# A change to a kernel

A Trainium2 kernel in raw Bass. Each change is traced through the code before it is run; then its result is given, and at the end why.

## The inputs

From the reference program:

~~~python
kernel_name = 'mk_recurrent_d2_jaxref_r8_5c15aa'
~~~

The reference program's inputs, by name, type and shape:

~~~text
L0_attn_hidden_states: float32 [8, 256, 256]
L0_attn_qkv_w: float32 [6144, 256]
L0_attn_out_w: float32 [256, 2048]
L0_attn_gate_w: float32 [2048, 256]
L0_attn_norm_w: float32 [2048]
L0_ffn_weight: int8 [256, 256]
L0_ffn_w_scale: float32 [256, 1]
L0_ffn_bias: float32 [256]
L1_attn_Wq: float32 [256, 256]
L1_attn_bq: float32 [256]
L1_attn_Wk: float32 [256, 256]
L1_attn_bk: float32 [256]
L1_attn_Wv: float32 [256, 256]
L1_attn_bv: float32 [256]
L1_attn_Wo: float32 [256, 256]
L1_attn_bo: float32 [256]
L1_ffn_expert_bias: float32 [8]
L1_ffn_gate_w: float32 [8, 256]
L1_ffn_w1: float32 [8, 128, 256]
L1_ffn_w2: float32 [8, 256, 128]
L1_ffn_w3: float32 [8, 128, 256]
L1_ffn_sw1: float32 [128, 256]
L1_ffn_sw2: float32 [256, 128]
L1_ffn_sw3: float32 [128, 256]
~~~

## The kernel

This version passes the check below. Parts that the changes do not touch are left out, as marked.

~~~python
from contextlib import ExitStack
import concourse.bass as bass
from concourse import mybir
ALU = mybir.AluOpType
ACT = mybir.ActivationFunctionType
AX = mybir.AxisListType
F32 = mybir.dt.float32
F32R = mybir.dt.float32r
F16 = mybir.dt.float16
BF16 = mybir.dt.bfloat16
I8 = mybir.dt.int8
I32 = mybir.dt.int32
U32 = mybir.dt.uint32
P = 128
BATCHES, SEQ, HID = 8, 256, 256
TOK = BATCHES * SEQ
TILES = TOK // P
CH = HID // P
HEADS0, D0 = 32, 64
PAIRS = HEADS0 // 2
GROUP = 512
GROUPS = TOK // GROUP
GT = GROUP // P
COLS = 4 * P
WROW = CH * COLS + HID + 1
STEPS = PAIRS * GROUPS
BODY = 2 * GROUPS
ROUND = 12582912.0
EARLY = BATCHES // 2
HEADS1, D1 = 16, 16
EXPERTS = 8
EX = EXPERTS + 1
EG = 3
BT = SEQ // P
UNITS = BT * (EX // EG)
QKVR = 3 * HID + EXPERTS
def wait(eng, sem, value):
    if isinstance(value, int) and value <= 0:
        return
    eng.wait_ge(sem, value)
# ... lines 41 to 44 left out
def build(nc, x_d, w0_d, ffn_w_d, ffn_sc_d, ffn_b_d, wqkv1_d, wo1_d, bq_d, bk_d, bv_d, bo_d,
          ebias_d, w13_d, w2_d, out_d):
    with ExitStack() as keep:
        def ksb(name, shape, dt):
            return keep.enter_context(nc.sbuf_tensor(name, shape, dt))
        bank = [keep.enter_context(nc.psum_tensor(f"bank{i}", [P, 512], F32)) for i in range(8)]
# ... lines 51 to 55 left out
        ones = ksb("ones", [P, 1], F32)
        xn1 = ksb("xn1", [P, BT, HID], F32)
        wqkv = ksb("wqkv", [P, CH, QKVR], F32)
        wqkv_in = keep.enter_context(nc.semaphore("wqkv_in"))
        with ExitStack() as layer0:
            def sb(name, shape, dt):
                return layer0.enter_context(nc.sbuf_tensor(name, shape, dt))
            ssq = sb("ssq", [P, TOK], F32)
            xn_hi = sb("xn_hi", [P, CH, TOK], F32R)
            xn_lo = sb("xn_lo", [P, CH, TOK], F32R)
            decay = sb("decay", [P, HEADS0, 2 * P], F32)
            mv = sb("mv", [P, TILES, 2], F32)
            rstd = sb("rstd", [P, TILES], F32)
            wb = sb("wb", [P, CH, HID], BF16)
            w_sc = sb("w_sc", [P, HID], F32)
            bias = sb("bias", [P, HID], F32)
            stage = [sb(f"w_stage{i}", [P, WROW], F32) for i in range(2)]
            w0_in = [layer0.enter_context(nc.semaphore(f"w0_in{i}")) for i in range(2)]
            w_hi = sb("w_hi", [P, 2, CH, COLS], F32R)
            w_lo = sb("w_lo", [P, 2, CH, COLS], F32R)
            half = sb("half", [P, TILES], F32)
            x_last_in = layer0.enter_context(nc.semaphore("x_last_in"))
# ... lines 78 to 94 stand in the diff
            return ctx.enter_context(nc.sbuf_tensor(name, shape, dt))
        def sem(name):
            return ctx.enter_context(nc.semaphore(name))
        xn = sb("xn", [P, 8, HID], F32)
# ... lines 99 to 105 left out
        w_in = sem("ffn_w_in")
# ... lines 107 to 122 left out
        NB = EARLY
        MORE = 4
# ... lines 125 to 206 left out
        def _(act):
            act.wait_ge(dist_ready, 2)
            for b in range(NB):
                ahead = HEADS0 - MORE * (NB - 1)
# ... lines 211 to 223 left out
        def _(pe):
# ... lines 225 to 232 left out
            pe.wait_ge(lo_done, GROUP // SEQ)
            pe.wait_ge(w_split, 1)
            for what in range(2):
                for c in range(CH):
                    cols = slice(what * P, (what + 1) * P)
                    for a, b in ((w_hi, xn_hi), (w_hi, xn_lo), (w_lo, xn_hi)):
# ... lines 239 to 247 stand in the diff
            return ctx.enter_context(nc.sbuf_tensor(name, shape, dt))
        def sem(name):
            return ctx.enter_context(nc.semaphore(name))
        wo = [sb(f"wo{i}", [P, HID], F32) for i in range(2)]
        wo_hi = [sb(f"wo_hi{i}", [P, HID], F32R) for i in range(2)]
        wo_lo = [sb(f"wo_lo{i}", [P, HID], F32R) for i in range(2)]
        q = sb("q", [P, GROUP], F32)
        k = sb("k", [P, GROUP], F32)
        q_hi = sb("q_hi", [P, GROUP], F32R)
        q_lo = sb("q_lo", [P, GROUP], F32R)
# ... lines 258 to 264 stand in the diff
        gated_lo = sb("gated_lo", [P, 2, GROUP], F32R)
        sq = sb("sq", [P, GROUP], F32)
        xn = sb("xn_late", [P, GT, HID], F32)
        stats = sb("stats_late", [P, GT, 6], F32)
        var = sb("var_late", [P, GT], F32)
        ms_first = sb("ms_first", [P, BT], F32)
# ... lines 271 to 277 left out
        q16 = sb("q16", [P, BT, HID], BF16)
        qT = sb("qT", [P, CH, SEQ], BF16)
        z = xq
        z16 = sb("z16", [P, BT, HID], F16)
# ... lines 282 to 288 stand in the diff
        tables_masked = sem("tables_masked")
        xn_done = sem("xn_late_done")
        xT_done = sem("xT_late_done")
        x_high = sem("x_high")
        x_low = sem("x_low")
# ... lines 294 to 297 left out
        scored = sem("scored")
        decayed = sem("decayed")
        attended = sem("attended")
        squared = sem("squared")
        ssq_added = sem("ssq_added")
        gated_done = sem("gated_done")
# ... lines 304 to 308 left out
        ms_first_done = sem("ms_first_done")
# ... lines 310 to 313 left out
        out_done = sem("out_done")
        int8_step = sem("int8_step")
        q_turned = sem("q_turned")
        linear_done = sem("linear_done")
        z_tanh = sem("z_tanh")
# ... lines 319 to 327 stand in the diff
            return slice(h * D0, (h + 1) * D0)
        def sequence(tensor, b):
            return tensor[:, 2 * b:2 * b + 2] if isinstance(b, int) else tensor[:, bass.ds(2 * b, 2)]
        @block.sync
        def _(sp):
            def load(pair, i):
                wait(sp, w_split, pair - 1)
                wait(sp, wo_ready, pair - 1)
                sp.dma_start(stage[i][:], w0_d[pair]).then_inc(w_in[i], 16)
# ... lines 337 to 340 left out
        def _(pool):
            def split(pair, i):
                pool.wait_ge(w_hi_done, pair + 1)
                wide = stage[i][:, 0:CH * COLS].rearrange("p (c n) -> p c n", c=CH)
                for cols, done in ((slice(2 * P, 3 * P), v_split), (slice(0, 2 * P), None),
                                   (slice(3 * P, 4 * P), w_split)):
                    part = pool.tensor_tensor(w_lo[:, i, :, cols], wide[:, :, cols],
# ... lines 348 to 350 left out
            def split_out_weights(pair, i):
                pool.wait_ge(wo_high, pair + 1)
                pool.tensor_tensor(wo_lo[i][:], wo[i][:], wo_hi[i][:].bitcast(F32), ALU.subtract)\
                    .then_inc(wo_split, 1)
            def split_gated(t, s):
                pool.wait_ge(gated_high, t + 1)
                pool.tensor_tensor(gated_lo[:, s % 2, :], gated[:], gated_hi[:, s % 2, :].bitcast(F32),
                                   ALU.subtract).then_inc(gated_split, 1)
            def add_squares(t, s):
                pool.wait_ge(squared, t + 1)
                g = s // 2
                wait(pool, ssq_added, t)
                pool.tensor_tensor(ssq[:, g * GROUP:(g + 1) * GROUP], ssq[:, g * GROUP:(g + 1) * GROUP],
# ... lines 364 to 379 stand in the diff
                pool.wait_ge(branch_first_done, 1)
                pool.tensor_tensor(x[:, 0:BT, :], x[:, 0:BT, :], xn[:, 0:BT, :], ALU.add).then_inc(x1_first_done, 1)
                pool.wait_ge(moment_step, 2 * GT + 2 + 2 * BT)
                pool.tensor_tensor(rstd[:, 0:BT], var[:, 0:BT], half[:, 0:BT], ALU.pow).then_inc(rstd_first_done, 1)
            pool.wait_ge(moment_step, 2 * GT + 1)
            pool.tensor_tensor(rstd[:, TILES - GT:TILES], var[:], half[:, 0:GT], ALU.pow).then_inc(rstd_late, 1)
            pool.memset(acc[:, TILES // 2:TILES, :], 0.0).then_inc(sums_cleared, 1)
            heads = decay[:, HEADS0 // 2:HEADS0, 0:P]
            pool.affine_select(out=heads, in_=heads, compare_op=ALU.is_ge, fill=0.0, base=0,
                               pattern=[[0, HEADS0 // 2], [1, P]], channel_multiplier=-1).then_inc(tables_masked, 1)
            steps(0)
# ... lines 391 to 430 stand in the diff
            def high_out_weights(pair, i, turn):
                act.wait_ge(wo_ready, pair + 1)
                wait(act, out_done, 2 * (BODY * turn - 1 + i))
                act.activation(wo_hi[i][:], wo[i][:], ACT.Copy).then_inc(wo_high, 1)
            def high_gated(t, s):
                act.wait_ge(gated_done, t + 1)
                wait(act, out_done, 2 * t - 2)
                act.activation(gated_hi[:, s % 2, :], gated[:], ACT.Copy).then_inc(gated_high, 1)
            def square(t, s):
                act.wait_ge(attended, t + 1)
                wait(act, ssq_added, t)
                act.activation(sq[:], bank[4][:], ACT.Square).then_inc(squared, 1)
            def tanh_z(b):
                act.wait_ge(int8_step, LINKS * b + 12)
                act.activation(thz[:], z16[:], ACT.Tanh, scale=0.5).then_inc(z_tanh, 1)
            def steps(it, last=False):
# ... lines 447 to 470 stand in the diff
                wait(dve, wo_split, pair - 1)
                dve.wait_ge(w_in[i], 16 * (turn + 1))
                dve.tensor_scalar(wo[i][:], stage[i][:, CH * COLS:CH * COLS + HID],
                                  stage[i][:, WROW - 1:WROW], 0.5, ALU.mult, ALU.mult).then_inc(wo_ready, 1)
# ... lines 475 to 482 stand in the diff
                wait(dve, scored, 4 * n)
                dve.tensor_tensor(q_lo[:], q[:], q_hi[:].bitcast(F32), ALU.subtract).then_inc(q_low, 1)
            def low_keys(n):
                dve.wait_ge(k_high, n + 1)
                wait(dve, scored, 4 * n)
# ... lines 488 to 503 stand in the diff
                    dve.wait_ge(int8_step, k + n)
                if s == 0:
                    dve.tensor_copy(mean_now[:], sequence(mv, b)[:, :, 0]).then_inc(int8_step, 1)
                    dve.tensor_copy(rstd_now[:], sequence(rstd, b)).then_inc(int8_step, 1)
                if s == 1:
# ... lines 509 to 512 left out
                    last.then_inc(int8_step, 1)
                if s == 2:
# ... lines 515 to 521 left out
                    dve.reciprocal(in_inv[:], in_sc[:]).then_inc(int8_step, 1)
                if s == 3:
# ... lines 524 to 527 left out
                    last.then_inc(int8_step, 1)
                    link(7)
                    dve.tensor_scalar(xq[:], xq[:], ROUND + 127.0, ROUND - 128.0, ALU.min, ALU.max)\
                        .then_inc(int8_step, 1)
# ... lines 532 to 548 stand in the diff
                    dve.tensor_tensor(sequence(g16, b), z16[:], sg16, ALU.mult)
            def int8_bias(b):
                dve.wait_ge(int8_step, LINKS * b + 11)
                for m in range(BT):
                    last = dve.tensor_tensor(z16[:, m, :], z[:, m, :], bias[:], ALU.add)
                last.then_inc(int8_step, 1)
            def last_moments():
                dve.wait_ge(x_last_in, 16)
                for m in range(GT):
                    dve.bn_stats(stats[:, m, :], x[:, TILES - GT + m, :]).then_inc(moment_step, 1)
# ... lines 559 to 564 left out
            def centre(s):
# ... lines 566 to 568 left out
                for m in range(GT):
                    t = 2 * EARLY + GT * s + m
                    last = dve.tensor_scalar(xn[:, m, :], x[:, t, :], mv[:, t, 0:1], rstd[:, t:t + 1],
                                             ALU.subtract, ALU.mult)
# ... lines 573 to 579 stand in the diff
                dve.wait_ge(rms_first_done, 1)
                for m in range(BT):
                    last = dve.scalar_tensor_tensor(xn[:, m, :], acc[:, m, :], rms_first[:, m:m + 1], g16[:, m, :],
                                                    ALU.mult, ALU.mult)
                last.then_inc(branch_first_done, 1)
            def first_moments():
# ... lines 586 to 591 left out
                dve.wait_ge(moment_step, 2 * GT + 1 + 2 * BT)
                dve.tensor_scalar(var[:, 0:BT], mv[:, 0:BT, 1], 1e-5, None, ALU.add).then_inc(moment_step, 1)
            def first_centre():
                dve.wait_ge(rstd_first_done, 1)
                for m in range(BT):
                    dve.tensor_scalar(xn1[:, m, :], x[:, m, :], mv[:, m, 0:1], rstd[:, m:m + 1],
                                      ALU.subtract, ALU.mult)
# ... lines 599 to 644 stand in the diff
            out_weights(1, 1, 0)
            last_moments()
            low_queries(0)
            low_keys(0)
            steps(0)
# ... lines 650 to 661 stand in the diff
                for c in range(CH):
                    for a, b in ((w_hi, xn_hi), (w_hi, xn_lo), (w_lo, xn_hi)):
# ... lines 664 to 733 stand in the diff
                    for tile in range(2):
                        for h in range(2):
                            r = slice(D0 * h, D0 * (h + 1))
                            cols = aw[:, 2 * b + h, 0:2 * P] if tile == 0 else aw[:, 2 * b + h, 2 * P:3 * P]
                            out = bank[4][r, b * SEQ + tile * P:(b + 1) * SEQ]
                            last = pe.matmul(out, v[:, s // 2 % 2, 2 * b + tile, s % 2, r], cols,
                                             start=(tile == 0), stop=(tile == 1))
                last.then_inc(attended, 1)
# ... lines 742 to 814 stand in the diff
def score_bank(n):
    return 1 + (1 if n == SLOTS - 1 else n % 3)
def score_bank_before(n):
    return {0: -4, 1: -1, 2: -2, SLOTS - 1: SLOTS - 3}.get(n, n - 3)
def layer_one(nc, bank, x, xn, acc, g16, ident, identb, ones, wqkv, wqkv_in, wo_d, bq_d, bk_d, bv_d, bo_d,
              ebias_d, w13_d, w2_d, out_d):
    ctx = ExitStack()
    def sb(name, shape, dt):
        return ctx.enter_context(nc.sbuf_tensor(name, shape, dt))
    def sem(name):
        return ctx.enter_context(nc.semaphore(name))
    GE = EG * P
    HH = HEADS1 // 2
    ms = sb("ms", [P, TILES], F32)
    half = sb("half1", [P, TILES], F32)
# ... lines 830 to 834 left out
    with nc.sbuf_tensor("w13", [P, EX // EG, CH, 2, GE], F32) as w13:
# ... lines 836 to 881 left out
    first = sb("first", [P, BT, EXPERTS], F32)
# ... lines 883 to 886 left out
    th = sb("th1", [P, GE], F32)
# ... lines 888 to 895 left out
    w_in = sem("w1_in")
# ... lines 897 to 918 left out
    v_proj = sem("v_proj")
# ... lines 920 to 925 left out
    scored = sem("scored1")
# ... lines 927 to 958 left out
        body(0, first=True)
# ... lines 960 to 986 left out
    def _(pool):
# ... lines 988 to 1038 left out
        def add(b):
# ... lines 1040 to 1043 left out
        def body(b, first=False, last=False):
# ... lines 1045 to 1064 left out
    def _(dve):
        dve.memset(one[:], 1.0).then_inc(once, 1)
        def constants():
# ... lines 1068 to 1072 left out
            dve.tensor_scalar(par[:, 0:1], row_i[:, 0:1], -0.25, 0.25, ALU.mult, ALU.add).then_inc(consts, 1)
            dve.tensor_copy(numberf[:], number[:]).then_inc(consts, 1)
            dve.wait_ge(w_in, 64)
            dve.wait_ge(consts, 9)
            for m in range(2):
                dve.tensor_scalar(bqm[:, m, :], bq[:], par[:, m:m + 1], None, ALU.mult).then_inc(once, 1)
            dve.wait_ge(once, 5)
        def split_qkv():
            dve.wait_ge(wqkv_high, 1)
# ... lines 1082 to 1088 stand in the diff
            wait(dve, x1_done, b - 1)
            for m in range(BT):
                last = dve.scalar_tensor_tensor(branch[:, m, :], sequence(acc, b)[:, m, :], rms_now[:, m:m + 1],
                                                sequence(g16, b)[:, m, :], ALU.mult, ALU.mult)
# ... lines 1093 to 1115 left out
        def queries(b, c):
            dve.wait_ge(qk_proj, 2 * b + c + 1)
            for m in range(2):
                last = dve.tensor_scalar(qm[:, m, c, :], bank[7][:, 0:SEQ], par[:, m:m + 1],
                                         bqm[:, m, c:c + 1], ALU.mult, ALU.add)
            last.then_inc(q_done, 1)
        def values(b, t):
            src = bank[6 * t]
            dve.wait_ge(v_proj, 2 * b + t + 1)
            wait(dve, v_late_done, b)
            for m in range(2):
                dve.tensor_tensor(vm[:, t, 0:HH // 2, m, m * D1:(m + 1) * D1],
                                  src[:, 0:HH * D1].rearrange("p (q m d) -> p q m d", q=HH // 2, m=2)[:, :, m, :],
                                  bv[:, 0:HH * D1].rearrange("p (q m d) -> p q m d", q=HH // 2, m=2)[:, :, m, :],
                                  ALU.add)
            dve.tensor_copy(v_late[:, t].rearrange("p h d -> p (h d)"), src[:, HH * D1:HID]).then_inc(v_read, 1)
# ... lines 1132 to 1167 left out
        def gate(b):
            dve.wait_ge(thy_done, b + 1)
            dve.scalar_tensor_tensor(gy[:], thy[:], 1.0, bank[6][:], ALU.add, ALU.mult).then_inc(gy_done, 1)
# ... lines 1171 to 1229 left out
        def body(b, first=False, last=False):
# ... lines 1231 to 1283 left out
        def high_x(b):
            act.wait_ge(xT_done, b + 1)
            act.activation(xh[:].rearrange("p c n -> p (c n)"), bank[0][:], ACT.Copy).then_inc(hi_done, 1)
        def keys(b, c):
            act.wait_ge(q_done, 2 * b + c + 1)
            act.activation(kT[:, c, :], bank[7][:, SEQ:2 * SEQ], ACT.Identity, bias=bk[:, c:c + 1])\
                .then_inc(k_done, 1)
# ... lines 1291 to 1329 left out
        def gate(b):
            act.wait_ge(y_done, b + 1)
            act.activation(thy[:], bank[6][:], ACT.Tanh, scale=0.5).then_inc(thy_done, 1)
# ... lines 1333 to 1346 left out
        def body(b, first=False, last=False):
# ... lines 1348 to 1379 left out
        def turn_x(b):
            wait(pe, xn_done, BT * b)
            wait(pe, s1_done, b - 1)
            for m in range(BT):
                for c in range(CH):
                    last = pe.transpose(bank[0][:, c * SEQ + m * P:c * SEQ + (m + 1) * P],
                                        xn[:, m, c * P:(c + 1) * P], ident[:])
            last.then_inc(xT_done, 1)
# ... lines 1388 to 1410 left out
        def scores(b, n):
            if n % HH == 0:
                pe.wait_ge(q_done, 2 * b + n // HH + 1)
                pe.wait_ge(k_done, 2 * b + n // HH + 1)
            wait(pe, exp_done, SLOTS * b + score_bank_before(n) + 1)
            h = ORDER[n]
            c, r = h // HH, slice(32 * (h % HH // 2), 32 * (h % HH // 2) + 32)
            out = bank[score_bank(n)]
            pe.matmul(out[:, 0:2 * P], qm[r, h % 2, c, P:SEQ], kT[r, c, :], start=True, stop=False)
            pe.matmul(out[:, 2 * P:3 * P], qm[r, h % 2, c, 0:P], kT[r, c, 0:P], start=False, stop=False)
            pe.matmul(out[:, P:3 * P], identb[:], causal[:], start=False, stop=True).then_inc(scored, 1)
# ... lines 1422 to 1515 left out
        def body(b, first=False, last=False):
# ... lines 1517 to 1558 left out
    def rows(name):
        v = a[name].reshape(1, -1)
        return np.broadcast_to(v, (P, v.shape[1]))
    heads = a["L0_attn_qkv_w"].reshape(PAIRS, 2, 3, D0, HID).transpose(0, 2, 1, 3, 4).reshape(PAIRS, 3 * P, HID)
    gates = a["L0_attn_gate_w"].reshape(PAIRS, P, HID)
# ... lines 1564 to 1597 left out
~~~

## The check

Each version is built for the chip and then run in the instruction-level simulator with its race detector on. The run must end, and the outputs must be finite and agree with the reference within bounds. A version can fail by a data race, a semaphore race, a deadlock, NaN or inf, wrong values, a read of memory that it has not written, or a refusal by the build. The simulator fills memory that was never written with NaN and refuses most reads of bytes that still belong to an earlier tile. The race detector takes semaphore waits and drains, with what follows from them, as order. Queue order serves between TensorE's matmuls and transposes, except in the row-tile case below; on another engine it does not order a compute instruction's write after an earlier compute instruction's read, whatever the distance. It also counts as data races, when nothing orders them, two engines on one PSUM bank and 32-partition quadrant, reads included; two matmuls from different row tiles of one tiling mode into one bank and quadrant; and two Pool instructions in which different Q7 cores both read or both write the same 16 partitions, the cores being counted from each operand's start partition. A wait on an engine's compute instruction covers its earlier compute instructions. Most reads of SBUF or PSUM bytes last written under another tensor's name are refused, padding included.

## Change 1, to the kernel above

~~~diff
--- before.py
+++ after.py
@@ -78,17 +78,18 @@
             w_hi_done = layer0.enter_context(nc.semaphore("w_hi_done"))
             w_split = layer0.enter_context(nc.semaphore("w_split"))
             v_split = layer0.enter_context(nc.semaphore("v_split"))
-            projected = layer0.enter_context(nc.semaphore("projected"))
+            q_proj = layer0.enter_context(nc.semaphore("q_proj"))
+            k_proj = layer0.enter_context(nc.semaphore("k_proj"))
             normalise(nc, bank, x, ident, identb, ones, xn_hi, xn_lo, decay, ssq, acc, mv, rstd, wb, w_sc, bias,
-                      stage, w0_in, w_hi, w_lo, w_hi_done, w_split, v_split, projected, half, x_last_in, wqkv, wqkv_in,
+                      stage, w0_in, w_hi, w_lo, w_hi_done, w_split, v_split, q_proj, k_proj, half, x_last_in, wqkv, wqkv_in,
                       x_d, w0_d, ffn_w_d, ffn_sc_d, ffn_b_d, wqkv1_d)
             linear_attention(nc, bank, ident, identb, ones, xn1, xn_hi, xn_lo, decay, acc, ssq, x, g16, mv, rstd,
-                             wb, w_sc, bias, stage, w0_in, w_hi, w_lo, w_hi_done, w_split, v_split, projected, half,
+                             wb, w_sc, bias, stage, w0_in, w_hi, w_lo, w_hi_done, w_split, v_split, q_proj, k_proj, half,
                              x_last_in, w0_d)
         layer_one(nc, bank, x, xn1, acc, g16, ident, identb, ones, wqkv, wqkv_in, wo1_d, bq_d, bk_d, bv_d, bo_d,
                   ebias_d, w13_d, w2_d, out_d)
 def normalise(nc, bank, x, ident, identb, ones, xn_hi, xn_lo, decay, ssq, acc, mv, rstd, wb, w_sc, bias,
-              stage, w0_in, w_hi, w_lo, w_hi_done, w_split, v_split, projected, half, x_last_in, wqkv, wqkv_in,
+              stage, w0_in, w_hi, w_lo, w_hi_done, w_split, v_split, q_proj, k_proj, half, x_last_in, wqkv, wqkv_in,
               x_d, w0_d, ffn_w_d, ffn_sc_d, ffn_b_d, wqkv1_d):
     with ExitStack() as ctx:
         def sb(name, shape, dt):
@@ -239,9 +240,9 @@
                         last = pe.matmul(bank[what][:], a[:, 0, c, cols], b[:, c, 0:GROUP],
                                          start=(c == 0 and a is w_hi and b is xn_hi),
                                          stop=(c == CH - 1 and a is w_lo))
-                last.then_inc(projected, 1)
+                last.then_inc(k_proj if what else q_proj, 1)
 def linear_attention(nc, bank, ident, identb, ones, xn1, xn_hi, xn_lo, decay, acc, ssq, x, g16, mv, rstd,
-                     wb, w_sc, bias, stage, w_in, w_hi, w_lo, w_hi_done, w_split, v_split, projected, half,
+                     wb, w_sc, bias, stage, w_in, w_hi, w_lo, w_hi_done, w_split, v_split, q_proj, k_proj, half,
                      x_last_in, w0_d):
     with ExitStack() as ctx:
         def sb(name, shape, dt):
@@ -258,7 +259,7 @@
         k_hi = sb("k_hi", [P, GROUP], F32R)
         k_lo = sb("k_lo", [P, GROUP], F32R)
         v = sb("v", [P, 2, GT, 2, P], F32)
-        th = sb("th", [P, GROUP], F32)
+        th = sb("th", [P, 2, GROUP], F32)
         aw = sb("aw", [P, 4, 3 * P], F32)
         gated = sb("gated", [P, GROUP], F32)
         gated_hi = sb("gated_hi", [P, 2, GROUP], F32R)
@@ -282,7 +283,12 @@
         thz = z
         sg16 = xn[:, 2, :].bitcast(F16).rearrange("p (t n) -> p t n", t=BT)
         wo_ready = sem("wo_ready")
-        activated = sem("activated")
+        q_act = sem("q_act")
+        k_act = sem("k_act")
+        v_proj = sem("v_proj")
+        v_act = sem("v_act")
+        g_proj = sem("g_proj")
+        g_act = sem("g_act")
         moment_step = sem("moment_step")
         rstd_late = sem("rstd_late")
         sums_cleared = sem("sums_cleared")
@@ -319,9 +325,7 @@
         acc_done = sem("acc_done")
         block = ctx.enter_context(nc.Block())
         LINKS = 13
-        def count(n, s, what):
-            kinds = ("q", "k", "gate") if s % 2 else ("q", "k", "v0", "v1", "gate")
-            return 4 * n + s % 2 + kinds.index(what) + 1
+        SCORE = (2, 3, 6, 7)
         def late(it, s):
             return isinstance(it, int) and it == 0 and s < (BATCHES - EARLY) // 2
         def rows(h):
@@ -364,16 +368,16 @@
                                    sq[:], ALU.add).then_inc(ssq_added, 1)
             def steps(it, last=False):
                 for s in range(BODY):
+                    t = it * BODY + s
                     if s >= BODY - 2 and not last:
                         split(2 * it + 2 + s % 2, s % 2)
+                    if s or not isinstance(it, int) or it:
+                        split_gated(t - 1, s + 1)
+                        add_squares(t - 1, (s - 1) % BODY)
+                    if s in (1, 2):
+                        split_out_weights(2 * it + s - 1, s - 1)
                     if last and s == BODY - 1:
                         first_sequence()
-                        split_gated(it * BODY + s, s)
-                    add_squares(it * BODY + s, s)
-                    if not (last and s == BODY - 1):
-                        split_gated(it * BODY + s, s)
-                    if s < 2:
-                        split_out_weights(2 * it + s, s)
             def first_sequence():
                 pool.wait_ge(ms_first_done, 1)
                 pool.tensor_tensor(rms_first[:], ms_first[:], half[:, 0:BT], ALU.pow).then_inc(rms_first_done, 1)
@@ -391,40 +395,40 @@
             with pool.Fori(1, STEPS // BODY - 1) as it:
                 steps(it)
             steps(STEPS // BODY - 1, True)
+            split_gated(STEPS - 1, BODY - 1)
+            add_squares(STEPS - 1, BODY - 1)
         @block.scalar
         def _(act):
-            def silu(n, s, what, src, dst):
-                act.wait_ge(projected, count(n, s, what))
-                act.activation(dst, src, ACT.Silu).then_inc(activated, 1)
             def high_x(i):
                 act.wait_ge(xT_done, i + 1)
                 act.activation(xn_hi[:, :, (EARLY + i) * SEQ:(EARLY + i + 1) * SEQ],
-                               bank[7][:].rearrange("p (c n) -> p c n", c=CH), ACT.Copy).then_inc(x_high, 1)
-            def qkv(n, s):
+                               bank[5][:].rearrange("p (c n) -> p c n", c=CH), ACT.Copy).then_inc(x_high, 1)
+            def queries(n):
+                act.wait_ge(q_proj, n + 1)
                 wait(act, q_low, n)
-                silu(n, s, "q", bank[0][:], q[:])
-                act.wait_ge(activated, count(n, s, "q"))
+                act.activation(q[:], bank[0][:], ACT.Silu).then_inc(q_act, 1)
+                act.wait_ge(q_act, n + 1)
                 wait(act, scored, 4 * n)
                 act.activation(q_hi[:], q[:], ACT.Copy).then_inc(q_high, 1)
-                if isinstance(n, int) and 0 < n and late(0, n - 1):
-                    high_x(2 * (n - 1))
+            def keys(n):
+                act.wait_ge(k_proj, n + 1)
                 wait(act, k_low, n)
-                silu(n, s, "k", bank[1][:], k[:])
-                act.wait_ge(activated, count(n, s, "k"))
+                act.activation(k[:], bank[1][:], ACT.Silu).then_inc(k_act, 1)
+                act.wait_ge(k_act, n + 1)
                 act.activation(k_hi[:], k[:], ACT.Copy).then_inc(k_high, 1)
-                if s % 2 == 0:
-                    for i in range(2):
-                        out = v[:, s // 2 % 2, 2 * i:2 * i + 2].rearrange("p t i n -> p (t i n)")
-                        silu(n, s, f"v{i}", bank[7 - 7 * i][:], out)
-                if isinstance(n, int) and 0 < n and late(0, n - 1):
-                    high_x(2 * (n - 1) + 1)
             def gate(n, s):
-                act.wait_ge(projected, count(n, s, "gate"))
-                wait(act, gated_done, n)
-                act.activation(th[:], bank[1][:], ACT.Tanh, scale=0.5).then_inc(activated, 1)
+                act.wait_ge(g_proj, n + 1)
+                wait(act, gated_done, n - 1)
+                act.activation(th[:, s % 2], bank[0][:], ACT.Tanh, scale=0.5).then_inc(g_act, 1)
+            def values(n, s):
+                for i in range(2):
+                    act.wait_ge(v_proj, n + i + 1)
+                    wait(act, attended, n - 2)
+                    out = v[:, s // 2 % 2, 2 * i:2 * i + 2].rearrange("p t i n -> p (t i n)")
+                    act.activation(out, bank[1 - i][:], ACT.Silu).then_inc(v_act, 1)
             def high_weights(pair, i, turn):
                 if not (isinstance(pair, int) and pair < 2):
-                    act.wait_ge(projected, count(BODY * turn - 2 + i, i, "gate"))
+                    act.wait_ge(g_proj, BODY * turn - 1 + i)
                 act.wait_ge(w_in[i], 16 * (turn + 1))
                 act.activation(w_hi[:, i], stage[i][:, 0:CH * COLS].rearrange("p (c n) -> p c n", c=CH),
                                ACT.Copy).then_inc(w_hi_done, 1)
@@ -447,24 +451,37 @@
                 for s in range(BODY):
                     t = it * BODY + s
                     more = not (last and s == BODY - 1)
-                    if s == 7:
-                        tanh_z(it)
+                    if s in (1, 2):
+                        high_out_weights(2 * it + s - 1, s - 1, it)
                     if s >= BODY - 2 and not last:
                         high_weights(2 * it + 2 + s % 2, s % 2, it + 1)
+                    if s or not isinstance(it, int) or it:
+                        square(t - 1, s + 1)
+                        high_gated(t - 1, s + 1)
                     if more:
-                        qkv(t + 1, s + 1)
-                    square(t, s)
+                        queries(t + 1)
+                    if late(it, s):
+                        high_x(2 * s)
+                    if more:
+                        keys(t + 1)
+                    if s == BODY - 1:
+                        tanh_z(it)
                     if more:
                         gate(t + 1, s + 1)
-                    high_gated(t, s)
-                    if s < 2:
-                        high_out_weights(2 * it + s, s, it)
-            qkv(0, 0)
+                    if late(it, s):
+                        high_x(2 * s + 1)
+                    if more and s % 2:
+                        values(t + 1, s + 1)
+            queries(0)
+            keys(0)
             gate(0, 0)
+            values(0, 0)
             steps(0)
             with act.Fori(1, STEPS // BODY - 1) as it:
                 steps(it)
             steps(STEPS // BODY - 1, True)
+            square(STEPS - 1, BODY - 1)
+            high_gated(STEPS - 1, BODY - 1)
         @block.vector
         def _(dve):
             def out_weights(pair, i, turn):
@@ -475,8 +492,9 @@
             def decays(t, j, pair):
                 dve.wait_ge(scored, 4 * t + j + 1)
                 head = 2 * pair + j % 2
-                dve.tensor_tensor(aw[:, j, 0:2 * P], bank[2 + j % 2][:, 0:2 * P], decay[:, head, :], ALU.mult)
-                dve.tensor_tensor(aw[:, j, 2 * P:3 * P], bank[2 + j % 2][:, 2 * P:3 * P],
+                wait(dve, attended, t)
+                dve.tensor_tensor(aw[:, j, 0:2 * P], bank[SCORE[j]][:, 0:2 * P], decay[:, head, :], ALU.mult)
+                dve.tensor_tensor(aw[:, j, 2 * P:3 * P], bank[SCORE[j]][:, 2 * P:3 * P],
                                   decay[:, head, 0:P], ALU.mult).then_inc(decayed, 1)
             def low_queries(n):
                 dve.wait_ge(q_high, n + 1)
@@ -488,16 +506,16 @@
                 dve.tensor_tensor(k_lo[:], k[:], k_hi[:].bitcast(F32), ALU.subtract).then_inc(k_low, 1)
             def gates(t, s):
                 dve.wait_ge(squared, t + 1)
-                dve.wait_ge(activated, count(t, s, "gate"))
+                dve.wait_ge(g_act, t + 1)
                 wait(dve, gated_split, t)
-                dve.scalar_tensor_tensor(gated[:], th[:], 1.0, bank[4][:], ALU.add, ALU.mult)\
+                dve.scalar_tensor_tensor(gated[:], th[:, s % 2], 1.0, bank[4][:], ALU.add, ALU.mult)\
                     .then_inc(gated_done, 1)
             def accumulate(t, s, u):
                 dve.wait_ge(out_done, 2 * t + u + 1)
                 wait(dve, acc_done, 2 * t + u - 1)
-                m = GT * (s % BODY // 2) + 2 * u
+                m = GT * (s // 2) + 2 * u
                 part = acc[:, m:m + 2, :].rearrange("p t n -> p (t n)")
-                dve.tensor_tensor(part, bank[5 + u][:], part, ALU.add).then_inc(acc_done, 1)
+                dve.tensor_tensor(part, bank[5][:], part, ALU.add).then_inc(acc_done, 1)
             def int8_layer(b, s):
                 k = LINKS * b
                 def link(n):
@@ -532,17 +550,17 @@
                 if s == 4:
                     link(8)
                     dve.tensor_scalar(q16[:], xq[:], -ROUND, None, ALU.add).then_inc(int8_step, 1)
-                if s == 5:
+                if s == 6:
                     dve.wait_ge(q_turned, b + 1)
-                    dve.tensor_copy(qT[:], bank[7][:, 0:HID].bitcast(BF16).rearrange("p (c n) -> p c n", c=CH))\
+                    dve.tensor_copy(qT[:], bank[5][:, 0:HID].bitcast(BF16).rearrange("p (c n) -> p c n", c=CH))\
                         .then_inc(int8_step, 1)
-                if s == 6:
+                if s == 7:
                     dve.wait_ge(linear_done, b + 1)
                     for m in range(BT):
-                        last = dve.scalar_tensor_tensor(z[:, m, :], bank[7][:, m * HID:(m + 1) * HID],
+                        last = dve.scalar_tensor_tensor(z[:, m, :], bank[5][:, m * HID:(m + 1) * HID],
                                                         in_sc[:, m:m + 1], w_sc[:], ALU.mult, ALU.mult)
                     last.then_inc(int8_step, 1)
-                if s == 7:
+                if s == 8:
                     dve.wait_ge(z_tanh, b + 1)
                     dve.tensor_scalar(sg16, thz[:], 0.5, 0.5, ALU.mult, ALU.add).then_inc(int8_step, 1)
                     link(13)
@@ -573,7 +591,7 @@
                 last.then_inc(xn_done, 1)
             def first_squares():
                 dve.wait_ge(squares_summed, BT)
-                dve.tensor_scalar(ms_first[:], bank[7][:, 0:BT], 1.0 / (HEADS0 * D0), 1e-5, ALU.mult, ALU.add)\
+                dve.tensor_scalar(ms_first[:], bank[1][:, 0:BT], 1.0 / (HEADS0 * D0), 1e-5, ALU.mult, ALU.add)\
                     .then_inc(ms_first_done, 1)
             def first_branch():
                 dve.wait_ge(acc_done, 2 * (STEPS - BODY + 2))
@@ -599,46 +617,50 @@
             def low_x(i):
                 dve.wait_ge(x_high, i + 1)
                 c = slice((EARLY + i) * SEQ, (EARLY + i + 1) * SEQ)
-                dve.tensor_tensor(xn_lo[:, :, c], bank[7][:].rearrange("p (c n) -> p c n", c=CH),
+                dve.tensor_tensor(xn_lo[:, :, c], bank[5][:].rearrange("p (c n) -> p c n", c=CH),
                                   xn_hi[:, :, c].bitcast(F32), ALU.subtract).then_inc(x_low, 1)
             def steps(it, last=False):
                 for s in range(BODY):
                     t = it * BODY + s
+                    first = isinstance(it, int) and it == 0
+                    more = not (last and s == BODY - 1)
                     if late(it, s):
                         centre(s)
-                    if isinstance(it, int) and it == 0 and s == BODY // 2:
+                    if first and s == BODY // 2:
                         dve.wait_ge(sums_cleared, 1)
                         dve.wait_ge(tables_masked, 1)
-                    if last and s == BODY - 1:
+                    if not more:
                         first_squares()
+                    if s or not first:
+                        gates(t - 1, s + 1)
+                    if s in (6, 7):
+                        int8_layer(it, s)
+                    if s == 7:
+                        int8_bias(it)
                     for j in range(4):
-                        if j == 2 and s == 6:
-                            int8_layer(it, s)
                         decays(t, j, 2 * it + s % 2)
-                    if not (last and s == BODY - 1):
-                        low_queries(t + 1)
-                    if s == 6:
-                        int8_bias(it)
                     if late(it, s):
                         low_x(2 * s)
+                    if more:
+                        low_queries(t + 1)
+                    if s < 5:
+                        int8_layer(it, s)
+                    if s >= 2 or not first:
+                        accumulate(t - 2, (s - 2) % BODY, 0)
+                    if more:
+                        low_keys(t + 1)
+                    if not more:
+                        first_branch()
                     if s == BODY - 1 and not last:
                         out_weights(2 * it + 2, 0, it + 1)
-                    if s not in (5, 6):
-                        int8_layer(it, s)
-                    if not (last and s == BODY - 1):
-                        low_keys(t + 1)
-                    if last and s == BODY - 1:
-                        first_branch()
-                    for u in range(2):
-                        if s or not isinstance(it, int) or it:
-                            accumulate(t - 1, s + BODY - 1, u)
-                    if last and s == BODY - 1:
+                    if s >= 2 or not first:
+                        accumulate(t - 2, (s - 2) % BODY, 1)
+                    if not more:
                         first_moments()
-                    if s == 5:
-                        int8_layer(it, s)
                     if late(it, s):
                         low_x(2 * s + 1)
-                    gates(t, s)
+                    if s == BODY - 1:
+                        int8_layer(it, BODY)
                     if s == BODY - 1 and not last:
                         out_weights(2 * it + 3, 1, it + 1)
             out_weights(0, 0, 0)
@@ -650,12 +672,15 @@
             with dve.Fori(1, STEPS // BODY - 1) as it:
                 steps(it)
             steps(STEPS // BODY - 1, True)
+            gates(STEPS - 1, BODY - 1)
+            for u in range(2):
+                accumulate(STEPS - 2, BODY - 2, u)
             first_centre()
             for u in range(2):
                 accumulate(STEPS - 1, BODY - 1, u)
         @block.tensor
         def _(pe):
-            def columns(n, s, what, out):
+            def columns(n, s, what, out, done):
                 i, g = s % 2, s % BODY // 2
                 toks = slice(g * GROUP, (g + 1) * GROUP)
                 cols = slice(what * P, (what + 1) * P)
@@ -664,70 +689,69 @@
                         last = pe.matmul(out, a[:, i, c, cols], b[:, c, toks],
                                          start=(c == 0 and a is w_hi and b is xn_hi),
                                          stop=(c == CH - 1 and a is w_lo))
-                last.then_inc(projected, 1)
-            def turn_x(i, t):
+                last.then_inc(done, 1)
+            def turn_x(i):
                 pe.wait_ge(xn_done, i // 2 + 1)
-                if i == 0:
-                    pe.wait_ge(activated, count(0, 0, "v0"))
-                else:
-                    pe.wait_ge(x_low, i)
-                if i == 3:
-                    pe.wait_ge(activated, count(2, 2, "v0"))
+                wait(pe, x_low, i)
                 for m in range(BT):
                     for c in range(CH):
-                        last = pe.transpose(bank[7][:, c * SEQ + m * P:c * SEQ + (m + 1) * P],
+                        last = pe.transpose(bank[5][:, c * SEQ + m * P:c * SEQ + (m + 1) * P],
                                             xn[:, BT * (i % 2) + m, c * P:(c + 1) * P], ident[:])
                 last.then_inc(xT_done, 1)
             def query(n, s, pair):
                 pe.wait_ge(w_split, pair + 1)
                 if isinstance(n, int) and EARLY <= n < BODY:
                     pe.wait_ge(x_low, 2 * (n // 2) - EARLY + 2)
-                wait(pe, activated, count(n - 1, s - 1, "q" if s % 2 == 0 else "v1"))
-                columns(n, s, 0, bank[0][:])
+                if s % 2:
+                    wait(pe, v_act, n + 1)
+                else:
+                    wait(pe, g_act, n)
+                columns(n, s, 0, bank[0][:], q_proj)
             def key(n, s):
-                wait(pe, activated, count(n - 1, s - 1, "gate"))
-                columns(n, s, 1, bank[1][:])
+                if s % 2:
+                    wait(pe, v_act, n)
+                else:
+                    wait(pe, k_act, n)
+                columns(n, s, 1, bank[1][:], k_proj)
+            def gate(n, s):
+                pe.wait_ge(q_act, n + 1)
+                columns(n, s, 3, bank[0][:], g_proj)
             def values(n, s, it):
                 for i in range(2):
                     if i:
-                        pe.wait_ge(activated, count(n, s, "q"))
+                        pe.wait_ge(g_act, n + 1)
                     else:
                         pe.wait_ge(v_split, 2 * it + 1 + (2 if s == BODY else 0))
-                        if isinstance(n, int) and 0 < n < BODY:
-                            pe.wait_ge(x_low, min(n + 1, BATCHES - EARLY))
-                        if s == BODY:
-                            pe.wait_ge(int8_step, LINKS * it + 11)
+                        pe.wait_ge(k_act, n + 1)
                     for m in range(2):
                         tile = GT * (s % BODY // 2) + 2 * i + m
                         toks = slice(tile * P, (tile + 1) * P)
                         for c in range(CH):
                             for a, b in ((xn_hi, w_hi), (xn_lo, w_hi), (xn_hi, w_lo)):
-                                last = pe.matmul(bank[7 - 7 * i][:, m * 2 * P:(m + 1) * 2 * P], a[:, c, toks],
+                                last = pe.matmul(bank[1 - i][:, m * 2 * P:(m + 1) * 2 * P], a[:, c, toks],
                                                  b[:, :, c, 2 * P:3 * P],
                                                  start=(c == 0 and a is xn_hi and b is w_hi),
                                                  stop=(c == CH - 1 and b is w_lo))
-                    last.then_inc(projected, 1)
-            def gate(n, s):
-                pe.wait_ge(activated, count(n, s, "k"))
-                columns(n, s, 3, bank[1][:])
-            def scores(t, s, b):
+                    last.then_inc(v_proj, 1)
+            def scores(t):
                 pe.wait_ge(q_low, t + 1)
                 pe.wait_ge(k_low, t + 1)
-                for h in range(2):
-                    wait(pe, decayed, 4 * t + 2 * b + h - 1)
-                at = b * SEQ
-                for o, keys, n in ((0, at, SEQ), (SEQ, at + P, P)):
-                    queries = slice(at + SEQ - n, at + SEQ)
-                    for a, m in ((k_hi, q_hi), (k_hi, q_lo), (k_lo, q_hi)):
-                        for h in range(2):
-                            part = pe.matmul(bank[2 + h][:, o:o + n], a[rows(h), keys:keys + P], m[rows(h), queries],
-                                             start=(a is k_hi and m is q_hi), stop=(a is k_lo))
-                            if o and a is k_lo:
-                                part.then_inc(scored, 1)
+                wait(pe, decayed, 4 * t)
+                for b in range(2):
+                    at = b * SEQ
+                    for o, keys, n in ((0, at, SEQ), (SEQ, at + P, P)):
+                        queries = slice(at + SEQ - n, at + SEQ)
+                        for a, m in ((k_hi, q_hi), (k_hi, q_lo), (k_lo, q_hi)):
+                            for h in range(2):
+                                part = pe.matmul(bank[SCORE[2 * b + h]][:, o:o + n], a[rows(h), keys:keys + P],
+                                                 m[rows(h), queries],
+                                                 start=(a is k_hi and m is q_hi), stop=(a is k_lo))
+                                if o and a is k_lo:
+                                    part.then_inc(scored, 1)
             def attend(t, s):
                 pe.wait_ge(decayed, 4 * t + 4)
                 if s % 2 == 0:
-                    pe.wait_ge(activated, count(t, s, "v1"))
+                    pe.wait_ge(v_act, t + 2)
                 wait(pe, gated_done, t)
                 wait(pe, squared, t)
                 for b in range(2):
@@ -742,73 +766,85 @@
             def sum_squares(m0, m1):
                 pe.wait_ge(ssq_added, STEPS - BODY + 2 * ((m1 + GT - 1) // GT))
                 for m in range(m0, m1):
-                    pe.matmul(bank[7][:, m:m + 1], ssq[:, m * P:(m + 1) * P], ones[:], start=True, stop=True)\
+                    pe.matmul(bank[1][:, m:m + 1], ssq[:, m * P:(m + 1) * P], ones[:], start=True, stop=True)\
                         .then_inc(squares_summed, 1)
             def turn_quantised(b):
                 pe.wait_ge(int8_step, LINKS * b + 9)
-                pe.wait_ge(activated, count(BODY * b + 6, 6, "v0"))
+                pe.wait_ge(acc_done, 2 * (BODY * b + 4))
                 for m in range(BT):
                     for c in range(CH):
-                        last = pe.transpose(bank[7][:].bitcast(BF16)[:, c * SEQ + m * P:c * SEQ + (m + 1) * P],
+                        last = pe.transpose(bank[5][:].bitcast(BF16)[:, c * SEQ + m * P:c * SEQ + (m + 1) * P],
                                             q16[:, m, c * P:(c + 1) * P], identb[:])
                 last.then_inc(q_turned, 1)
             def linear(b):
                 pe.wait_ge(int8_step, LINKS * b + 10)
+                pe.wait_ge(acc_done, 2 * (BODY * b + 5))
                 for m in range(BT):
                     for c in range(CH):
-                        last = pe.matmul(bank[7][:, m * HID:(m + 1) * HID], qT[:, c, m * P:(m + 1) * P],
+                        last = pe.matmul(bank[5][:, m * HID:(m + 1) * HID], qT[:, c, m * P:(m + 1) * P],
                                          wb[:, c, :], start=(c == 0), stop=(c == CH - 1))
                 last.then_inc(linear_done, 1)
-            def back(t, s, pair):
+            def back(t, s, pair, u):
                 i = s % 2
                 pe.wait_ge(gated_split, t + 1)
                 pe.wait_ge(wo_split, pair + 1)
-                for u in range(2):
-                    wait(pe, acc_done, 2 * t + u - 1)
-                    for m in range(2):
-                        toks = slice((2 * u + m) * P, (2 * u + m + 1) * P)
-                        for a, b in ((gated_hi, wo_hi), (gated_hi, wo_lo), (gated_lo, wo_hi)):
-                            last = pe.matmul(bank[5 + u][:, m * HID:(m + 1) * HID], a[:, s % 2, toks], b[i][:],
-                                             start=(a is gated_hi and b is wo_hi), stop=(a is gated_lo))
-                    last.then_inc(out_done, 1)
+                wait(pe, acc_done, 2 * t + u)
+                for m in range(2):
+                    toks = slice((2 * u + m) * P, (2 * u + m + 1) * P)
+                    for a, b in ((gated_hi, wo_hi), (gated_hi, wo_lo), (gated_lo, wo_hi)):
+                        last = pe.matmul(bank[5][:, m * HID:(m + 1) * HID], a[:, s % 2, toks], b[i][:],
+                                         start=(a is gated_hi and b is wo_hi), stop=(a is gated_lo))
+                last.then_inc(out_done, 1)
             def steps(it, last=False):
                 for s in range(BODY):
                     t = it * BODY + s
+                    first = isinstance(it, int) and it == 0
                     more = not (last and s == BODY - 1)
+                    ahead = 2 * it + (s + 1) % 2 + (2 if s == BODY - 1 else 0)
+                    behind = 2 * it + s % 2 - (2 if s < 2 else 0)
                     if not more:
-                        pe.wait_ge(int8_step, LINKS * (BATCHES - 1) + 11)
+                        pe.wait_ge(k_act, STEPS)
                         sum_squares(0, BT)
-                    scores(t, s, 0)
+                    if s or not first:
+                        attend(t - 1, s + 1)
+                    scores(t)
                     if s == 6:
+                        turn_quantised(it)
+                    if s == 7:
                         linear(it)
                     if more:
-                        query(t + 1, s + 1, 2 * it + (s + 1) % 2 + (2 if s == BODY - 1 else 0))
-                    scores(t, s, 1)
+                        query(t + 1, s + 1, ahead)
                     if late(it, s):
-                        turn_x(2 * s, t)
+                        turn_x(2 * s)
                     if more:
                         key(t + 1, s + 1)
-                    if s or not isinstance(it, int) or it:
-                        back(t - 1, s + BODY - 1, 2 * it + (s + 1) % 2 - (2 if s == 0 else 0))
+                    if s in (6, 7):
+                        pe.wait_ge(int8_step, LINKS * it + s + 4)
+                    if first and s == 2:
+                        pe.wait_ge(x_low, BATCHES - EARLY)
+                    if s >= 2 or not first:
+                        back(t - 2, s, behind, 0)
+                    if more:
+                        gate(t + 1, s + 1)
+                    if s >= 2 or not first:
+                        back(t - 2, s, behind, 1)
+                    if late(it, s):
+                        turn_x(2 * s + 1)
                     if more and s % 2:
                         values(t + 1, s + 1, it)
-                    if late(it, s):
-                        turn_x(2 * s + 1, t)
-                    if s == 5:
-                        turn_quantised(it)
-                    attend(t, s)
-                    if not more:
-                        pe.wait_ge(ms_first_done, 1)
-                        sum_squares(BT, TILES - GT)
-                    if more:
-                        gate(t + 1, s + 1)
+            gate(0, 0)
             values(0, 0, 0)
-            gate(0, 0)
             steps(0)
             with pe.Fori(1, STEPS // BODY - 1) as it:
                 steps(it)
             steps(STEPS // BODY - 1, True)
-            back(STEPS - 1, BODY - 1, PAIRS - 1)
+            pe.wait_ge(ms_first_done, 1)
+            sum_squares(BT, TILES - GT)
+            attend(STEPS - 1, BODY - 1)
+            for u in range(2):
+                back(STEPS - 2, BODY - 2, PAIRS - 2, u)
+            for u in range(2):
+                back(STEPS - 1, BODY - 1, PAIRS - 1, u)
             sum_squares(TILES - GT, TILES)
 ORDER = [4 * k + i for k in range(HEADS1 // 4) for i in (0, 2, 1, 3)]
 SLOTS = len(ORDER)
@@ -1082,7 +1118,7 @@
             dve.tensor_tensor(wqkv_lo[:, :, 0:2 * HID], wqkv[:, :, 0:2 * HID],
                               wqkv_hi[:, :, 0:2 * HID].bitcast(F32), ALU.subtract).then_inc(wqkv_split, 1)
         def squares():
-            dve.tensor_scalar(ms[:], bank[7][:, 0:TILES], 1.0 / (HEADS0 * D0), 1e-5, ALU.mult, ALU.add)\
+            dve.tensor_scalar(ms[:], bank[1][:, 0:TILES], 1.0 / (HEADS0 * D0), 1e-5, ALU.mult, ALU.add)\
                 .then_inc(ms_done, 1)
         def layer0_branch(b):
             dve.wait_ge(rms_done, b)
~~~

### Trace

1. Hunks in diff order.
 - `projected` is split into `q_proj` and `k_proj`, passed through both functions; the preamble matmuls increment one each.
 - `th` grows to `[P, 2, GROUP]`, adding 2 KiB per partition. `activated` becomes `q_act, k_act, v_act, g_act`, with new `v_proj, g_proj`. `count` goes; `SCORE = (2, 3, 6, 7)` arrives.
 - Pool `steps`: `split_gated`, `add_squares` and `split_out_weights` move one step later; a tail is added.
 - ACT: `qkv` becomes `queries`, `keys`, `values`. Gate goes to bank 0, values to banks 1 and 0, `high_x` to bank 5. `square` and `high_gated` run for t-1.
 - DVE: `decays` uses the four score banks, `gates` reads `th[:, s % 2]`, `accumulate` reads bank 5, int8 stages move by one, sums of squares come from bank 1.
 - PE: `columns` takes `done`; `attend` runs one step late, `back` two steps late, with bank 5 shared by turns, int8 and output.
 - Layer one's `squares` reads bank 1.

2. Startup semaphores. The preamble leaves `q_proj` = 1 and `k_proj` = 1. ACT `queries(0)` passes `q_proj >= 1` and raises `q_act` and `q_high` to 1. `keys(0)` does likewise for k. PE `gate(0, 0)` waits `q_act >= 1` before overwriting bank 0, then raises `g_proj` to 1. ACT `gate(0, 0)` writes `th[:, 0]` and `g_act` = 1. PE `values(0, 0, 0)` waits `k_act >= 1` for bank 1 and `g_act >= 1` for bank 0, giving `v_proj` = 2. ACT follows to `v_act` = 2. Nothing blocks here.

3. Is bank 0 or 1 overwritten while ACT reads it at s=0? `query(1, 1, 1)` waits `v_act >= 2`, the read of bank 0 by i=1. `key(1, 1)` waits `wait(pe, v_act, n)` with n=1, the read of bank 1 by i=0. At s=1, `query(2, 2, ...)` waits `g_act >= 2`, and `key(2, 2)` waits `k_act >= 2`. Each wait names the latest reader of its bank, so these closures hold for both parities.

4. Does s=0 complete? PE `scores(0)` has `q_low >= 1` and `k_low >= 1` from DVE's `low_queries(0)` and `low_keys(0)`. It makes `scored` = 4 over banks 2, 3, 6, 7. `turn_x(0)` needs `xn_done >= 1` from `centre(0)`. ACT `queries(1)` needs `q_proj >= 2` and `scored >= 4`, then `high_x(0)` gets `xT_done` = 1. DVE does four `decays`, then `low_x(0)`, so PE `turn_x(1)` can pass `x_low >= 1` on bank 5. `low_queries(1)` and `low_keys(1)` follow `q_high` and `k_high` = 2. No cycle appears in the printed waits; DVE stage 0's link body is partly left out.

5. Score banks: j=0 to 3 give 2, 3, 6, 7; head rows 0-63 use j even and rows 64-127 use j odd, so the two row tiles keep separate banks. `wait(pe, decayed, 4 * t)` covers reuse. The wait on `attended` >= t in `decays` protects `aw` from the previous attend. At s=1 this needs `attended >= 1`, raised by PE `attend` for step 0 before `scores(1)`. It closes.

6. That late attend takes parameters. At s=1, it=0 the call is `attend(t - 1, s + 1)`, that is `attend(0, 2)`. Its waits are `decayed >= 4` (met by the four decays of step 0), then, as 2 is even, `v_act >= t + 2` = 2 (met in step 2). `gated_done` and `squared` are compared with 0 and skipped. So it issues.

7. Which half of v does it read? The operand is `v[:, s // 2 % 2, 2 * b + tile, s % 2, r]`. With s=2 it gives `v[:, 1, ..., 0, r]`. The parity index is right: step 0 has parity 0. The slot index is 2 // 2 % 2 = 1. The write for step 0 is ACT's `values(0, 0)`: `v[:, s // 2 % 2, ...]` with s=0, hence slot 0. Adding 2 to the local step keeps `s % 2` but flips `s // 2 % 2`.

8. Might slot 1 have been written earlier by someone else? Its first writer is ACT `values(2, 2)`, called at s=1 by `if more and s % 2: values(t + 1, s + 1)`. That waits `v_proj >= 3`. `v_proj` reaches 3 only in PE `values(2, 2, 0)`, which stands after `attend(0, 2)` in PE's own order. So the first write of slot 1 is strictly later than the read, on every schedule. `v` belongs to this function's fresh allocation; no printed line clears it. Its bytes are either never written or last written under the preamble's names.

9. Is the flip perhaps consistent elsewhere? At s=2, `attend(1, 3)` reads slot 1, while step 1 should use slot 0. At s=0 of a Fori trip, `attend(t - 1, 1)` reads slot 0, while the previous step has local s=7 and data in slot 1. The tail `attend(STEPS - 1, BODY - 1)` uses 7 // 2 % 2 = 1, the true slot, so the tail and the loop disagree. The writer uses true local steps (8 wraps to slot 0), so the loop is wrong throughout.

10. The other shifted parameters: `split_gated`, `high_gated` and `gates` use only `s % 2`, so +2 is harmless. `add_squares` needs s // 2 and receives `(s - 1) % BODY`, the true step. `accumulate` gets `(s - 2) % BODY`. `back` takes s for t-2 and uses parity only. These close.

11. Could a race come ahead of the read? Bank 5 before that point is used only by `turn_x(0)` and `turn_x(1)`, chained by `x_high` and `x_low`. Bank 4 has its first use in this attend. `back(0, ...)` at s=2 waits `x_low >= 4`. `gated_hi` reuse: ACT waits `out_done >= 2t - 2`, matching the two slots. Bank 5 later: `turn_quantised` waits `acc_done >= 2(8b + 4)`, which covers `back` of step 8b+3, called at s=5; `linear` waits one pair more. `back` at s=6 and 7 waits `int8_step` 13b+10 and 13b+11, the reads of the turned and linear results. No earlier fault shows.

12. Weighing. The split semaphores and bank reuse trace cleanly through the start. The certain fault is the first trip of the delayed attend: it reads `v` slot 1 before anything writes it. The simulator should refuse that read at step 1, before wrong sums can reach an output. The loop would read a swapped slot even had the bytes been initialised. The forecast is a read of unwritten or foreign bytes.

Verdict before the run: it reads memory that it has not written, or goes out of bounds (chance of passing: 3 in 100).

### Result

The version read memory that it had not written, or went out of bounds.

~~~text
RuntimeError: Attempt to read data for sbuf tensor v (id: 47) accessed memory that's uninitialized
~~~

## Trying a fix

Step 7 found it: the message's tensor `v` is the operand that `attend(0, 2)` indexes at slot 1, still unwritten by step 8. The loop call needs the true local step, `(s - 1) % BODY`, as `add_squares` already receives; the tail call is right.

~~~diff
--- before.py
+++ after.py
@@ -807,5 +807,5 @@
                         sum_squares(0, BT)
                     if s or not first:
-                        attend(t - 1, s + 1)
+                        attend(t - 1, (s - 1) % BODY)
                     scores(t)
                     if s == 6:
~~~

At s=1 the call reads slot 0; at s=0 of a later trip it gets 7 and reads slot 1, as written. Parity is unchanged, so the wait on `v_act` still falls on even steps. ACT's wait for `attended` >= n - 2 protects both older readers of the slot. No space or count changes. The remaining risk is a hidden fault in bank 5's sharing or in left-out lines, such as layer one's first use of bank 1. Chance of passing: 82 in 100.

The patched version passed the check.

The run confirms the cause and the cure: the loop's attend now indexes the slot that ACT wrote, and the simulator found no second fault behind it; the patched version was not run on a chip. The patch adds no wait and gives up no part of the change, and the attend stays one step late.

## Why change 1 failed

The deciding rule, that memory must be written before it is read, comes from the check. Before the change the call was `attend(t, s)`, so reader and writer took the slot from the same local step.

A chip would be harmed too. By the code, the first attend would multiply leftover bytes, and the later ones inside `steps` would read the other slot. Not run on a chip.

The trace in hindsight. The verdict was right. Steps 7 and 8 decided it: the slot arithmetic, then the proof that slot 1 has no earlier writer. One phrase in step 1 is false: "int8 stages move by one". Only stages 5, 6 and 7 move, to 6, 7 and 8; stages 0 to 4 keep their numbers. In step 4 the phrase "DVE stage 0's link body is partly left out" is false too: `link` is printed whole, with the one line `dve.wait_ge(int8_step, k + n)`, and so is stage 0; the left-out lines of `int8_layer` stand in stages 1 to 3. The verdict rests on neither phrase. The patched version's pass supports steps 3, 5, 10 and 11 in the simulator, on bank reuse, the score banks, the harmless parity shifts and the sharing of bank 5, and the absence of a deadlock in step 4.

To carry over. When a software-pipelined call is moved a step later, evaluate every index made from the passed local step, not only its parity: `s + 1` in place of `s - 1` keeps `s % 2` but flips `s // 2 % 2`.
